# Transformer layer with self-attention, cross-attention, MLP and top-two mixture of experts

A Trainium2 kernel in Tile, and a series of changes to it. Each change is traced through the code, then its result is given.

The attention phase is laid out in Python as numbered steps: `by_query` and `by_key` hold the `maxima` and `weights` matmul groups of each block, and `extra` holds everything else. The loop traces the steps in pairs of one odd and one even step, first the interleaved matmuls of `issue`, then their readers, then the extras with `weighted` sorted last. PE keeps exactly this order through `manual_schedule`, while the other engines may reorder ready work, and the framework derives all semaphores from the order in which accesses are traced. Queries and keys are split into three bf16 parts, regrouped through DRAM into four groups of 32 partitions, and masked by spare rows and, in the diagonal blocks, by accumulating the planes of `eye` or `eye_q` times `tri_q` or `tri_k`; the exponentials land in `wt` tiles that `weighted` consumes. The later phases run the MLP in chunks of four tiles, choose two experts per token and combine all experts in PSUM.

## The inputs

The reference program's inputs, by name, type and shape:

~~~text
L0_attn_hidden_states: float32 [32, 256, 128]
L0_attn_encoder_hidden_states: float32 [1, 256, 128]
L0_attn_scorer_logits: float32 [1, 256]
L0_attn_ln1_g: float32 [128]
L0_attn_ln1_b: float32 [128]
L0_attn_c_attn_w: float32 [128, 384]
L0_attn_c_attn_b: float32 [384]
L0_attn_attn_proj_w: float32 [128, 128]
L0_attn_attn_proj_b: float32 [128]
L0_attn_lnx_g: float32 [128]
L0_attn_lnx_b: float32 [128]
L0_attn_q_attn_w: float32 [128, 128]
L0_attn_q_attn_b: float32 [128]
L0_attn_x_kv_w: float32 [128, 256]
L0_attn_x_kv_b: float32 [256]
L0_attn_x_proj_w: float32 [128, 128]
L0_attn_x_proj_b: float32 [128]
L0_attn_ln2_g: float32 [128]
L0_attn_ln2_b: float32 [128]
L0_attn_fc_w: float32 [128, 512]
L0_attn_fc_b: float32 [512]
L0_attn_mlp_proj_w: float32 [512, 128]
L0_attn_mlp_proj_b: float32 [128]
L0_ffn_gate_w: float32 [128, 8]
L0_ffn_gate_b: float32 [8]
L0_ffn_sw1: float32 [1, 128, 256]
L0_ffn_sb1: float32 [1, 256]
L0_ffn_sw2: float32 [1, 128, 128]
L0_ffn_sb2: float32 [1, 128]
L0_ffn_rw1: float32 [8, 128, 256]
L0_ffn_rb1: float32 [8, 256]
L0_ffn_rw2: float32 [8, 128, 128]
L0_ffn_rb2: float32 [8, 128]
~~~

## The kernel

This version passes the check below.

~~~python
from contextlib import ExitStack
import concourse.bass as bass
import concourse.tile as tile
from concourse import mybir
from concourse._compat import with_exitstack
from concourse.masks import make_identity
F32 = mybir.dt.float32
BF16 = mybir.dt.bfloat16
AF = mybir.ActivationFunctionType
ALU = mybir.AluOpType
AX = mybir.AxisListType
PSUM = bass.MemoryType.PSUM
P = 128
D = 128
S = 256
NH = 16
HD = 8
NG = 4
NJ = 4
FF = 512
NE = 8
EPS = 1e-5
SCALE = HD ** -0.5
NEG = -1e30
LAG = 13
V_BUFS = 4
QK_BUFS = 4
AHEAD = 7
COLS = ["ln1_g", "ln1_b", "lnx_g", "lnx_b", "ln2_g", "ln2_b", "bq", "bk", "bqx", "bkx", "bv", "bvx"]
C_FC = len(COLS)
C_B1 = C_FC + FF // P
NCOL = C_B1 + 2 * (NE + 1)
R_BO, R_BOX, R_BM, R_SC = 0, D, 2 * D, 3 * D
R_GB = R_SC + S
NROW = R_GB + NE
@with_exitstack
def transformer_moe_kernel(ctx: ExitStack, tc: tile.TileContext, ins, out: bass.AP):
    nc = tc.nc
    x_in = ins["x"]
    NT = x_in.shape[0] // P
    NB = NT // 2
    const = ctx.enter_context(tc.tile_pool(name="const", bufs=1))
    h_all = const.tile([P, NT, D], F32, name="h_all")
    xv = x_in.rearrange("(n p) d -> p n d", p=P)
    cols = const.tile([P, NCOL], F32, name="cols")
    nc.scalar.dma_start(out=cols, in_=ins["cols"])
    rows = const.tile([P, NROW], F32, name="rows")
    def weight(name, shape, src, eng):
        t = const.tile(shape, F32, name=name)
        eng.dma_start(out=t, in_=src)
        return t
    wqkv = weight("wqkv", [P, 3 * D], ins["c_attn_w"], nc.scalar)
    nc.scalar.dma_start(out=rows, in_=ins["rows"].partition_broadcast(P))
    wo = weight("wo", [P, D], ins["attn_proj_w"], nc.scalar)
    wox = weight("wox", [P, D], ins["x_proj_w"], nc.scalar)
    wkvx = weight("wkvx", [P, 2 * D], ins["x_kv_w"], nc.scalar)
    enc = weight("enc", [P, 2, D], ins["enc"].rearrange("(n p) d -> p n d", p=P), nc.scalar)
    wqx = weight("wqx", [P, D], ins["q_attn_w"], nc.scalar)
    def col(i):
        return cols[:, i : i + 1]
    c_of = {n: col(i) for i, n in enumerate(COLS)}
    def row(at, n):
        return rows[:, at : at + n]
    ident = const.tile([P, P], F32, name="ident")
    make_identity(nc, ident)
    ident_b = const.tile([P, P], BF16, name="ident_b")
    make_identity(nc, ident_b)
    nhalf = const.tile([P, 4], F32, name="nhalf")
    nc.gpsimd.memset(nhalf, -0.5)
    strips = const.tile([P, 9 * P + 2 * 32], BF16, name="strips")
    eyes = strips[:, 0 : 9 * P].rearrange("p (a n) -> p a n", n=P)
    eye = eyes[:, 0:4, :]
    eye_q = {False: eye, True: eyes[:, 4:9, :]}
    tri_q, tri_k = strips[:, 9 * P : 9 * P + 32], strips[:, 9 * P + 32 : 9 * P + 64]
    q_spare = {cross: const.tile([HD, S], BF16, name=f"q_spare{int(cross)}") for cross in (False, True)}
    k_spare = const.tile([HD, 3, S], BF16, name="k_spare")
    parts = const.tile([1, 3, S], BF16, name="parts")
    mod32 = const.tile([P, 3 * NJ], F32, name="mod32")
    div32 = const.tile([P, 4], F32, name="div32")
    pick = const.tile([P, NJ, P], BF16, name="pick")
    def spares():
        for cross, t in q_spare.items():
            nc.gpsimd.memset(t, 0.0)
            nc.gpsimd.affine_select(out=t, in_=t, compare_op=ALU.is_ge, fill=NEG, base=2 * cross,
                                    pattern=[[1, S]], channel_multiplier=-32)
        nc.gpsimd.memset(q_spare[True][0:1], 1.0)
        nc.gpsimd.memset(k_spare, 0.0)
        first = k_spare[:, 0, :]
        nc.gpsimd.memset(first, 1.0)
        nc.gpsimd.affine_select(out=first, in_=first, compare_op=ALU.is_ge, fill=0.0, base=0,
                                pattern=[[1, S]], channel_multiplier=-32)
        nc.gpsimd.affine_select(out=first, in_=first, compare_op=ALU.is_ge, fill=0.0, base=31,
                                pattern=[[-1, S]], channel_multiplier=32)
    def diagonals():
        nc.gpsimd.memset(strips[0:32], 0.0)
        for t, n, base in ((eye, 4, 0), (eye_q[True], 5, -2)):
            nc.gpsimd.affine_select(out=t[0:32], in_=t[0:32], compare_op=ALU.not_equal, fill=1.0, base=base,
                                    pattern=[[32, n], [-1, P]], channel_multiplier=1)
        for t, m in ((tri_q, 1), (tri_k, -1)):
            nc.gpsimd.affine_select(out=t[0:32], in_=t[0:32], compare_op=ALU.is_ge, fill=NEG, base=0,
                                    pattern=[[-m, 32]], channel_multiplier=m)
        for g in range(1, NG):
            nc.sync.dma_start(out=strips[32 * g : 32 * g + 32], in_=strips[0:32])
    def logit_parts():
        left = const.tile([1, S], F32, name="left")
        nc.vector.tensor_scalar(left, rows[0:1, R_SC : R_SC + S], -3e38, None, ALU.max)
        for i in range(3):
            nc.vector.tensor_copy(parts[:, i, :], left)
            if i < 2:
                nc.vector.tensor_tensor(left, left, parts[:, i, :], ALU.subtract)
    def picks():
        nc.vector.tensor_reduce(
            mod32, ident.rearrange("p (t r) -> p r t", r=32)[:, 0 : 3 * NJ, :], AX.X, ALU.add)
        nc.vector.tensor_reduce(div32, ident.rearrange("p (t r) -> p t r", r=32), AX.X, ALU.add)
        pick_j = const.tile([P, NJ], F32, name="pick_j")
        nc.vector.tensor_reduce(pick_j, mod32.rearrange("p (t j) -> p j t", j=NJ), AX.X, ALU.add)
        nc.vector.tensor_copy(pick, pick_j.unsqueeze(2).to_broadcast([P, NJ, P]))
    bqs = const.tile([P, 2], F32, name="bqs")
    nc.vector.tensor_scalar(bqs[:, 0:1], c_of["bq"], SCALE, None, ALU.mult)
    nc.vector.tensor_scalar(bqs[:, 1:2], c_of["bqx"], SCALE, None, ALU.mult)
    ps = ctx.enter_context(tc.tile_pool(name="ps", bufs=8, space=PSUM))
    def bank(name):
        return ps.tile([P, 512], F32, tag="ps", name=name)
    out_bias = {cross: const.tile([P, 1, D], F32, name=f"out_bias{int(cross)}") for cross in (False, True)}
    def out_biases():
        for cross, name, w, at in ((False, "bv", wo, R_BO), (True, "bvx", wox, R_BOX)):
            wide = const.tile([P, P], F32, name=f"{name}_wide")
            nc.vector.tensor_copy(wide, c_of[name].to_broadcast([P, P]))
            pb = bank("pb")
            nc.tensor.matmul(pb[:, 0:D], lhsT=wide, rhs=w, start=True, stop=True)
            nc.vector.tensor_tensor(out_bias[cross][:, 0, :], pb[:, 0:D], row(at, D), ALU.add)
    def moments(pool, srcs, tag):
        n = len(srcs)
        st = pool.tile([P, n, 6], F32, tag=f"st{tag}", name="st")
        mv = pool.tile([P, n, 2], F32, tag=f"mv{tag}", name="mv")
        for i, s in enumerate(srcs):
            nc.vector.bn_stats(st[:, i, :], s)
            nc.vector.bn_aggr(mv[:, i, :], st[:, i, :])
        return mv
    def rsqrt(pool, mv, mul, add, tag):
        n = mv.shape[1]
        r = pool.tile([P, n], F32, tag=f"r{tag}", name="r")
        nc.gpsimd.tensor_scalar(r, mv[:, :, 1], mul, add, ALU.mult, ALU.add)
        nc.gpsimd.tensor_tensor(r, r, nhalf[:, 0:n], ALU.pow)
        return r
    def normed(dst, src, mv, r, i):
        nc.vector.tensor_scalar(dst, src, mv[:, i, 0:1], r[:, i : i + 1], ALU.subtract, ALU.mult)
    with ExitStack() as actx:
        wk = actx.enter_context(tc.tile_pool(name="wk", bufs=3))
        wl = actx.enter_context(tc.tile_pool(name="wl", bufs=5))
        wtp = actx.enter_context(tc.tile_pool(name="wtp", bufs=22))
        kx = actx.enter_context(tc.tile_pool(name="kx", bufs=1))
        dram = actx.enter_context(tc.tile_pool(name="dram", bufs=1, space=bass.MemoryType.DRAM))
        def transposed(srcs, g, b, dst):
            pt = bank("pt_x")
            for i, s in enumerate(srcs):
                nc.tensor.transpose(pt[:, i * P : (i + 1) * P], s, ident)
            n = len(srcs) * P
            if g is None:
                nc.scalar.copy(dst, pt[:, 0:n])
            else:
                nc.scalar.activation(dst, pt[:, 0:n], AF.Identity, bias=b, scale=g)
        def query_rows(name):
            return dram.tile([NJ, 32, 4, S], BF16, name=name)
        def key_rows(name):
            return dram.tile([NJ, 32, 4, 3, S], BF16, name=name)
        q_rows = {cross: [query_rows(f"q{int(cross)}{i}") for i in range(QK_BUFS)] for cross in (False, True)}
        k_rows = [key_rows(f"k{i}") for i in range(QK_BUFS)]
        kx_rows = key_rows("kx")
        def fill_spare(d, src):
            n = len(src.shape) - 1
            if n == 1:
                to = d.rearrange("c (g d) i t -> d (c g) i t", d=HD)[:, :, 3, :]
                nc.sync.dma_start(out=to, in_=src.unsqueeze(1).to_broadcast([HD, NJ * NG, S]))
            else:
                to = d.rearrange("c (g d) i j t -> d (c g) i (j t)", d=HD)[:, :, 3, :]
                nc.sync.dma_start(out=to, in_=src.rearrange("d j t -> d (j t)").unsqueeze(1).to_broadcast([HD, NJ * NG, 3 * S]))
        def projected(*todo):
            n = len(todo)
            pq = bank("pq")
            for i, (w, xT, _, _, _) in enumerate(todo):
                nc.tensor.matmul(pq[:, i * S : i * S + S], lhsT=w, rhs=xT, start=True, stop=True)
            x = wk.tile([P, n, S], F32, tag="qk", name="qk", bufs=2)
            for i, (_, _, bias, scale, _) in enumerate(todo):
                nc.scalar.activation(x[:, i, :], pq[:, i * S : i * S + S], AF.Identity, bias=bias, scale=scale)
            p = wk.tile([P, n, 3, S], BF16, tag="qkp", name="qkp", bufs=2)
            nc.gpsimd.tensor_copy(p[:, :, 0, :], x)
            nc.gpsimd.tensor_tensor(x, x, p[:, :, 0, :], ALU.subtract)
            nc.gpsimd.tensor_copy(p[:, :, 1, :], x)
            nc.gpsimd.tensor_tensor(p[:, :, 2, :], x, p[:, :, 1, :], ALU.subtract)
            for i, (_, _, _, _, d) in enumerate(todo):
                if len(d.shape) == 4:
                    nc.sync.dma_start(out=d.rearrange("c m i t -> (c m) i t")[:, 0:3, :], in_=p[:, i])
                else:
                    nc.sync.dma_start(
                        out=d.rearrange("c m i j t -> (c m) i (j t)")[:, 0:3, :],
                        in_=p[:, i].rearrange("p j t -> p (j t)").unsqueeze(1).to_broadcast([P, 3, 3 * S]))
        def load_queries(t, d):
            nc.sync.dma_start(out=t, in_=d.rearrange("c m i t -> (m i) c t"))
        def load_keys(t, d):
            nc.sync.dma_start(out=t.rearrange("p c j t -> p c (j t)"), in_=d.rearrange("c m i j t -> (m i) c (j t)"))
        qs = {cross: [kx.tile([P, NJ, S], BF16, name=f"qs{int(cross)}{i}") for i in range(QK_BUFS)]
              for cross in (False, True)}
        krs = [kx.tile([P, NJ, 3, S], BF16, name=f"kr{i}") for i in range(QK_BUFS)]
        krx = kx.tile([P, NJ, 3, S], BF16, name="krx")
        WINDOW = (0, 32, 82, 114)
        VW = 164
        def of_heads(t, n):
            return t.rearrange("p s (j x) -> p s j x", x=41)[:, :, :, 0:n]
        def values(w, xT, dst):
            pv = bank("pv")
            for t in range(2):
                nc.tensor.matmul(pv[:, t * D : (t + 1) * D], lhsT=xT[:, t * P : (t + 1) * P], rhs=w,
                                 start=True, stop=True)
            for t in range(2):
                nc.scalar.copy(of_heads(dst[:, t], HD),
                               pv[:, t * D : (t + 1) * D].rearrange("p (s j d) -> p s j d", j=NJ, d=HD))
        v_pads = [kx.tile([P, 2, NG, VW], F32, name=f"vpad{i}") for i in range(V_BUFS)]
        v_cross = kx.tile([P, 2, NG, VW], F32, name="vpadx")
        def value_frame(t):
            nc.vector.memset(t, 0.0)
            for kb in range(2):
                nc.vector.memset(of_heads(t[:, kb], HD + 1)[:, :, :, HD : HD + 1], 1.0)
        mps = {}
        for cross in (False, True):
            for qb in range(2):
                for i in range(2):
                    mps[cross, qb, i] = kx.tile([P, NG, 32], BF16, name=f"mparts{int(cross)}{qb}{i}")
        def max_frames(cross):
            for qb in range(2):
                for i in range(2):
                    nc.gpsimd.memset(mps[cross, qb, i], 0.0)
        encT = kx.tile([P, S], F32, name="encT")
        def encoder_rows():
            fill_spare(kx_rows, k_spare)
            to = kx_rows.rearrange("c (g d) i j t -> d (c g) i (j t)", d=HD)[0:1, :, 3, :]
            nc.sync.dma_start(out=to, in_=parts.rearrange("d j t -> d (j t)").unsqueeze(1).to_broadcast([1, NJ * NG, 3 * S]))
        def encoder_turned():
            transposed([enc[:, 0, :], enc[:, 1, :]], None, None, encT)
        def encoder_keys():
            projected((wkvx[:, 0:D], encT, c_of["bkx"], 1.0, kx_rows))
            load_keys(krx, kx_rows)
        def encoder_values():
            value_frame(v_cross)
            values(wkvx[:, D : 2 * D], encT, v_cross)
        held = {}
        def take(key, x):
            assert key not in held, key
            held[key] = x
        def give(key, x):
            assert held.pop(key) is x
        class Attention:
            def __init__(self, b, cross):
                self.b, self.cross = b, cross
                self.hs = [h_all[:, 2 * b + t, :] for t in range(2)]
                self.ms, self.mp, self.wts, self.avs, self.done = {}, {}, {}, {}, 0
            def load(self):
                self.x = wl.tile([P, 2, D], F32, tag="x", name="x")
                nc.sync.dma_start(out=self.x, in_=xv[:, 2 * self.b : 2 * self.b + 2, :])
            def spares(self):
                i = self.b % QK_BUFS
                fill_spare(q_rows[self.cross][i], q_spare[self.cross])
                if not self.cross:
                    fill_spare(k_rows[i], k_spare)
            def normed_in(self):
                self.xn = wk.tile([P, 2, D], F32, tag="xn", name="xn")
                if self.cross:
                    mv = moments(wk, self.hs, "a")
                    r = rsqrt(wk, mv, 1.0, EPS, "a")
                    for t in range(2):
                        normed(self.xn[:, t, :], self.hs[t], mv, r, t)
                else:
                    xs = [self.x[:, t, :] for t in range(2)]
                    mv = moments(wk, xs, "a")
                    r1 = rsqrt(wk, mv, 1.0, EPS, "a")
                    r2 = rsqrt(wk, mv, 1.0 + EPS, EPS * EPS, "b")
                    for t in range(2):
                        normed(self.xn[:, t, :], xs[t], mv, r2, t)
                        normed(self.hs[t], xs[t], mv, r1, t)
            def biased(self):
                h = h_all[:, 2 * self.b : 2 * self.b + 2, :]
                nc.gpsimd.tensor_tensor(h, h, out_bias[self.cross].to_broadcast([P, 2, D]), ALU.add)
            def turned(self):
                self.xT = wk.tile([P, S], F32, tag="xT", name="xT")
                n = "lnx" if self.cross else "ln1"
                transposed([self.xn[:, 0, :], self.xn[:, 1, :]], c_of[n + "_g"], c_of[n + "_b"], self.xT)
            def projections(self):
                i = self.b % QK_BUFS
                take(("qs", self.cross, i), self)
                self.qs = qs[self.cross][i]
                dq = q_rows[self.cross][i]
                if self.cross:
                    projected((wqx, self.xT, bqs[:, 1:2], SCALE, dq))
                    load_queries(self.qs, dq)
                    self.kr, self.vp = krx, v_cross
                    return
                take(("kr", i), self)
                self.kr = krs[i]
                projected((wqkv[:, 0:D], self.xT, bqs[:, 0:1], SCALE, dq),
                          (wqkv[:, D : 2 * D], self.xT, c_of["bk"], 1.0, k_rows[i]))
                load_queries(self.qs, dq)
                load_keys(self.kr, k_rows[i])
            def values(self):
                take(("v", self.b % V_BUFS), self)
                self.vp = v_pads[self.b % V_BUFS]
                if self.b < V_BUFS:
                    value_frame(self.vp)
                values(wqkv[:, 2 * D : 3 * D], self.xT, self.vp)
            def query_halves(self):
                out = []
                for qb in range(2):
                    n = 4 if qb == 0 and not self.cross else 2
                    out += [(qb, range(j, j + n), gp) for j in range(0, NJ, n) for gp in range(2)]
                return out
            def maxima(self, qb, js, gp):
                nk = S if qb else (P + 2 if self.cross else P)
                n = len(js)
                if qb not in self.ms:
                    self.ms[qb] = wl.tile([P, NG, NJ], F32, tag="m", name="m")
                m = self.ms[qb]
                work, tiles = {}, []
                for g in (2 * gp, 2 * gp + 1):
                    st = slice(32 * g, 32 * g + 32)
                    t3 = bank("sc")[:, 0 : n * nk].rearrange("p (c k) -> p c k", k=nk)
                    tiles.append((g, t3))
                    todo = [(nk, t3[:, c, :], self.qs[st, j, qb * P : qb * P + P], self.kr[st, j, part, 0:nk],
                             (c, part) == (0, 0)) for c, j in enumerate(js) for part in range(3)]
                    for a in range(5 if self.cross and not qb else 4):
                        k0 = qb * P + 32 * a
                        w = min(32, nk - k0)
                        todo.append((n * w, t3[:, :, k0 : k0 + w], eye_q[self.cross][st, a, :],
                                     tri_q[st, 0:w].unsqueeze(1).to_broadcast([32, n, w]), False))
                    work[g] = todo
                def after():
                    for g, t3 in tiles:
                        nc.vector.tensor_reduce(m[:, g, js[0] : js[0] + n], t3, AX.X, ALU.max, negate=True)
                return work, after
            def split(self, qb):
                m = self.ms[qb]
                mp = self.mp[qb] = mps[self.cross, qb, self.b % 2]
                r = wk.tile([P, NG, NJ], F32, tag="mr", name="mr")
                for i in range(3):
                    p = mp[:, :, NJ * i : NJ * i + NJ]
                    nc.gpsimd.tensor_copy(p, m if i == 0 else r)
                    if i < 2:
                        nc.gpsimd.tensor_tensor(r, m if i == 0 else r, p, ALU.subtract)
            def turned_maxima(self, qb):
                if qb == 0:
                    self.mT = wl.tile([P, S], BF16, tag="mT", name="mT")
                pt = ps.tile([P, P], BF16, tag="ps", name="pt_m")
                nc.tensor.transpose(pt, self.mp[qb].rearrange("p g r -> p (g r)"), ident_b)
                nc.scalar.copy(self.mT[:, qb * P : qb * P + P], pt)
            def key_halves(self):
                out = []
                for kb in range(2):
                    n = 4 if kb and not self.cross else 2
                    out += [(kb, range(j, j + n), gp) for j in range(0, NJ, n) for gp in range(2)]
                return out
            def queries(self, kb):
                q0 = 0 if kb == 0 else (P - 2 if self.cross else P)
                return q0, S - q0
            def weights(self, kb, js, gp):
                q0, nq = self.queries(kb)
                n = len(js)
                work, tiles = {}, []
                for g in (2 * gp, 2 * gp + 1):
                    st = slice(32 * g, 32 * g + 32)
                    t = bank("st")[:, 0 : n * nq]
                    t3 = t.rearrange("p (c q) -> p c q", q=nq)
                    tiles.append((g, t))
                    todo = []
                    for c, j in enumerate(js):
                        for part in range(3):
                            todo.append((nq, t3[:, c, :], self.kr[st, j, part, kb * P : kb * P + P],
                                         self.qs[st, j, q0:S], (c, part) == (0, 0)))
                        todo.append((nq, t3[:, c, :], pick[st, j, :], self.mT[st, q0:S], False))
                    for a in range(4):
                        at = 32 * a - (2 if self.cross and kb == 0 else 0)
                        skip = max(0, -at)
                        w = 32 - skip
                        todo.append((n * w, t3[:, :, at + skip : at + 32], eye[st, a, :],
                                     tri_k[st, skip:32].unsqueeze(1).to_broadcast([32, n, w]), False))
                    work[g] = todo
                def after():
                    for g, t in tiles:
                        w = wtp.tile([P, 512], F32, tag="wt", name="wt")
                        nc.scalar.activation(w[:, 0 : n * nq], t, AF.Exp)
                        for c, j in enumerate(js):
                            self.wts[kb, g, j] = w[:, c * nq : (c + 1) * nq]
                    self.done += 1
                    if self.done == len(self.key_halves()):
                        give(("qs", self.cross, self.b % QK_BUFS), self)
                        if not self.cross:
                            give(("kr", self.b % QK_BUFS), self)
                return work, after
            def weighted(self, qb):
                av = bank("av")[:, 0:S].rearrange("p (h q) -> p h q", h=2)
                todo = []
                for kb in range(2):
                    at, _ = self.queries(kb)
                    q0 = max(at, qb * P)
                    n = (qb + 1) * P - q0
                    if n > 0:
                        todo += [(kb, j, g, q0 - qb * P, q0 - at, n) for j in range(NJ) for g in range(NG)]
                for i, (kb, j, g, to, q, n) in enumerate(todo):
                    nc.tensor.matmul(
                        av[32 * g : 32 * g + 32, j // 2, to : to + n],
                        lhsT=self.vp[:, kb, g, WINDOW[j] : WINDOW[j] + 32], rhs=self.wts[kb, g, j][:, q : q + n],
                        start=i < NG, stop=i >= len(todo) - NG, skip_group_check=True)
                avs = self.avs[qb] = wk.tile([P, 2, P], F32, tag="avs", name="avs", bufs=6)
                nc.scalar.copy(avs, av)
                if qb:
                    self.wts = {}
                    if not self.cross:
                        give(("v", self.b % V_BUFS), self)
            def back(self):
                pa = bank("pa").rearrange("p (t h r) -> p t h r", t=2, h=2)
                for t in range(2):
                    for h in range(2):
                        nc.tensor.transpose(pa[:, t, h, :], self.avs[t][:, h, :], ident)
                rec = wk.tile([P, 2, 2, NG, 2], F32, tag="rec", name="rec")
                self.a = wk.tile([P, 2, NG, NJ, HD], F32, tag="a", name="a")
                for t in range(2):
                    of = pa[:, t].rearrange("p h (s r) -> p h s r", r=32)[:, :, :, 0:18].rearrange(
                        "p h s (j x) -> p h s j x", x=9)
                    nc.vector.reciprocal(rec[:, t], of[:, :, :, :, HD])
                    nc.vector.tensor_tensor(self.a[:, t].rearrange("p s (h j) d -> p h s j d", h=2), of[:, :, :, :, 0:HD],
                                            rec[:, t].unsqueeze(4).to_broadcast([P, 2, NG, 2, HD]), ALU.mult)
            def turned_back(self):
                pt = bank("pt_a")
                for t in range(2):
                    nc.tensor.transpose(pt[:, t * P : t * P + P],
                                        self.a[:, t].rearrange("p s j d -> p (s j d)"), ident)
                self.aT = wk.tile([P, S], F32, tag="aT", name="aT")
                nc.scalar.copy(self.aT, pt[:, 0:S])
            def joined(self):
                po = bank("po")
                for t in range(2):
                    nc.tensor.matmul(po[:, t * D : t * D + D], lhsT=self.aT[:, t * P : t * P + P],
                                     rhs=wox if self.cross else wo, start=True, stop=True)
                nc.vector.tensor_tensor(h_all[:, 2 * self.b : 2 * self.b + 2, :],
                                        po[:, 0 : 2 * D].rearrange("p (t d) -> p t d", t=2),
                                        h_all[:, 2 * self.b : 2 * self.b + 2, :], ALU.add)
        def issue(*works):
            todo = {}
            for w in works:
                for g, t in w.items():
                    todo.setdefault(g, []).extend(t)
            done = dict.fromkeys(todo, 0)
            while todo:
                g = min(todo, key=lambda g: done[g])
                cost, dst, lhsT, rhs, start = todo[g].pop(0)
                done[g] += cost + 8
                nc.tensor.matmul(dst, lhsT=lhsT, rhs=rhs, start=start, stop=False, skip_group_check=True)
                if not todo[g]:
                    del todo[g]
        pairs = [(Attention(b, False), Attention(b, True)) for b in range(NB)]
        extra, filled = {}, {}
        def on(step, f, *args):
            extra.setdefault(step, []).append((f, args))
        def full(step, cost, f, *args):
            e = step + step % 2
            if filled.get(e, 0) + cost > 1.9 and filled.get(e + 2, 0) < filled.get(e, 0):
                e += 2
            filled[e] = filled.get(e, 0) + cost
            on(e, f, *args)
            return e
        by_query, by_key, first, free = {}, {}, {}, {}
        at = begun = ended = 0
        cross = True
        while ended < NB:
            ready = ended < begun and first[ended] <= at
            cross = begun == NB or (ready and not cross) or begun - ended == AHEAD
            if cross:
                x = pairs[ended][1]
                at = max(at, first[ended])
                ended += 1
            else:
                x = pairs[begun][0]
                begun += 1
            at = max(at, *(free.get((x.cross, what, x.b % n), at) for what, n in (("qk", QK_BUFS), ("v", V_BUFS))))
            at += at % 2
            halves, keys = x.query_halves(), x.key_halves()
            s = at
            at += len(halves)
            if not x.cross:
                on(s - 22, x.load)
            on(s - 18, x.normed_in)
            if x.b < QK_BUFS:
                on(s - 17, x.spares)
            on(s + 2, x.biased)
            e = full(s - 14, 0.35, x.turned)
            e = full(e + 2, 0.5 if x.cross else 0.9, x.projections)
            assert e <= s - 8, (e, s)
            if not x.cross:
                full(e + 2, 0.55, x.values)
            for i, h in enumerate(halves):
                by_query[s + i] = (x, h)
            for qb in range(2):
                last = s + max(i for i, h in enumerate(halves) if h[0] == qb)
                on(last + 1, x.split, qb)
                e = full(last + 3, 0.13, x.turned_maxima, qb)
                assert e < s + LAG
            for i, h in enumerate(keys):
                by_key[s + LAG + i] = (x, h)
            end = s + LAG + len(keys)
            free[x.cross, "qk", x.b % QK_BUFS] = end + 14
            half = end if x.cross else s + LAG + sum(h[0] == 0 for h in keys)
            e = full(half + 1, 1.2 if x.cross else 0.9, x.weighted, 0)
            e = full(max(e, end + 1), 1.8, x.weighted, 1)
            free[x.cross, "v", x.b % V_BUFS] = e + 12
            e = full(e + 2, 0.5, x.back)
            e = full(e + 2, 0.25, x.turned_back)
            e = full(e + 2, 0.6, x.joined)
            first[x.b] = e + 20
        on(-18, spares)
        on(-15, diagonals)
        on(-13, max_frames, False)
        on(-11, picks)
        on(-9, out_biases)
        full(-5, 0.5, encoder_turned)
        on(-5, logit_parts)
        on(-4, encoder_rows)
        full(-2, 0.5, encoder_keys)
        full(0, 0.5, encoder_values)
        on(2, max_frames, True)
        with tc.manual_schedule(engines={mybir.EngineType.PE}):
            s = min(extra) // 2 * 2 - 1
            while s <= max(extra):
                works = []
                for t in (s, s + 1):
                    works += [x.maxima(*h) for x, h in [by_query[t]]] if t in by_query else []
                    works += [x.weights(*h) for x, h in [by_key[t]]] if t in by_key else []
                issue(*[w for w, _ in works])
                for _, after in works:
                    after()
                for f, args in sorted(extra.get(s, []) + extra.get(s + 1, []),
                                      key=lambda e: e[0].__name__ == "weighted"):
                    f(*args)
                s += 2
    late = ctx.enter_context(tc.tile_pool(name="late", bufs=1))
    x_all = late.tile([P, NT, D], F32, name="x_all")
    wfc = late.tile([P, FF], F32, name="wfc")
    nc.sync.dma_start(out=wfc, in_=ins["fc_w"])
    wmlp = late.tile([P, FF // P, D], F32, name="wmlp")
    nc.sync.dma_start(out=wmlp, in_=ins["mlp_proj_w"].rearrange("(c p) d -> p c d", p=P))
    wgate = late.tile([P, NE], F32, name="wgate")
    nc.sync.dma_start(out=wgate, in_=ins["gate_w"])
    for i in range(0, NT, 8):
        nc.sync.dma_start(out=x_all[:, i : i + 8, :], in_=xv[:, i : i + 8, :])
    w1 = late.tile([P, NE + 1, 2 * D], F32, name="w1")
    w2 = late.tile([P, NE + 1, D], F32, name="w2")
    nc.sync.dma_start(out=w1[:, 0:NE, :], in_=ins["rw1"].rearrange("e d f -> d e f"))
    nc.sync.dma_start(out=w1[:, NE, :], in_=ins["sw1"])
    nc.sync.dma_start(out=w2[:, 0:NE, :], in_=ins["rw2"].rearrange("e f d -> f e d"))
    nc.sync.dma_start(out=w2[:, NE, :], in_=ins["sw2"])
    xnT = h_all.rearrange("p n d -> p (n d)")
    lg = late.tile([P, NT, NE], F32, name="lg")
    CH = 4
    NCH = NT // CH
    cwp = late.tile([P, NT, 32], BF16, name="cwp")
    nc.gpsimd.memset(cwp, 0.0)
    nc.gpsimd.memset(cwp[:, :, 3 * NE : 3 * NE + 1], 1.0)
    rank = late.tile([P, NE], F32, name="rank")
    for e in range(NE):
        nc.gpsimd.memset(rank[:, e : e + 1], float(NE - e))
    sel_e = late.tile([P, NE], F32, name="sel_e")
    nc.vector.tensor_reduce(
        sel_e, ident.rearrange("p (t r) -> p r t", r=32)[:, 0:NE, :], AX.X, ALU.add)
    for i in range(1, 3):
        more = late.tile([P, NE], F32, name=f"sel_{i}")
        nc.vector.tensor_reduce(
            more, ident.rearrange("p (t r) -> p r t", r=32)[:, NE * i : NE * i + NE, :], AX.X, ALU.add)
        nc.vector.tensor_tensor(sel_e, sel_e, more, ALU.add)
    sel = late.tile([P, NE, P], BF16, name="sel")
    nc.vector.tensor_copy(sel, sel_e.unsqueeze(2).to_broadcast([P, NE, P]))
    bias2 = late.tile([P, D], F32, name="bias2")
    nc.gpsimd.memset(bias2, 0.0)
    for t in range(4):
        for i in range(3):
            at = 32 * t + NE * i
            nc.sync.dma_start(out=bias2[at : at + NE, :], in_=ins["rb2"])
        nc.sync.dma_start(out=bias2[32 * t + 3 * NE : 32 * t + 3 * NE + 1, :], in_=ins["sb2"])
    bias3 = late.tile([P, 3, D], BF16, name="bias3")
    def in_parts(eng, dst, src):
        for i in range(3):
            eng.tensor_copy(dst[i], src)
            if i < 2:
                eng.tensor_tensor(src, src, dst[i], ALU.subtract)
    in_parts(nc.gpsimd, [bias3[:, i, :] for i in range(3)], bias2)
    GC = 4
    def choose(pool, k):
        n = GC * CH
        t0 = k * n
        def big_t(name):
            return pool.tile([P, n, NE], F32, tag=name, name=name)
        def small_t(name):
            return pool.tile([P, n], F32, tag=name, name=name)
        def bc(a):
            return a.unsqueeze(2).to_broadcast([P, n, NE])
        rank_b = rank.unsqueeze(1).to_broadcast([P, n, NE])
        def first_of(src, mx, name):
            at = big_t(f"at{name}")
            nc.vector.tensor_tensor(at, src, bc(mx), ALU.is_equal)
            nc.vector.tensor_tensor(at, at, rank_b, ALU.mult)
            top = small_t(f"top{name}")
            nc.vector.tensor_reduce(top, at, AX.X, ALU.max)
            one = big_t(f"one{name}")
            nc.vector.tensor_tensor(one, at, bc(top), ALU.is_equal)
            return one
        l = lg[:, t0 : t0 + n, :]
        mx1 = small_t("mx1")
        nc.vector.tensor_reduce(mx1, l, AX.X, ALU.max)
        pr = big_t("pr")
        nc.vector.tensor_tensor(pr, l, bc(mx1), ALU.subtract)
        nc.scalar.activation(pr, pr, AF.Exp)
        yield
        den = small_t("den")
        nc.vector.tensor_reduce(den, pr, AX.X, ALU.add)
        nc.vector.reciprocal(den, den)
        nc.vector.tensor_tensor(pr, pr, bc(den), ALU.mult)
        yield
        one1 = first_of(l, mx1, "1")
        yield
        rest = big_t("rest")
        nc.vector.scalar_tensor_tensor(rest, one1, NEG, l, ALU.mult, ALU.add)
        mx2 = small_t("mx2")
        nc.vector.tensor_reduce(mx2, rest, AX.X, ALU.max)
        yield
        one2 = first_of(rest, mx2, "2")
        nc.vector.tensor_tensor(one1, one1, one2, ALU.add)
        nc.vector.tensor_tensor(pr, pr, one1, ALU.mult)
        yield
        in_parts(nc.vector, [cwp[:, t0 : t0 + n, NE * i : NE * i + NE] for i in range(3)], pr)
    ch_ = ctx.enter_context(tc.tile_pool(name="choose", bufs=1))
    with ExitStack() as mctx:
        wk = mctx.enter_context(tc.tile_pool(name="wkm", bufs=3))
        gp_ = mctx.enter_context(tc.tile_pool(name="gelu", bufs=3))
        def shift(mv, r, tag):
            s = wk.tile([P, CH], F32, tag=f"s{tag}", name="s")
            nc.gpsimd.tensor_tensor(s, mv[:, :, 0], r, ALU.mult)
            nc.gpsimd.tensor_scalar(s, s, -1.0, None, ALU.mult)
            return s
        def tiles_of(t):
            return [t[:, i, :] for i in range(CH)]
        class Chunk:
            def __init__(self, c):
                self.c = c
                self.sl = slice(c * CH, c * CH + CH)
                self.hs = h_all[:, self.sl, :]
                self.xs = x_all[:, self.sl, :]
            def wide(self, name, bufs):
                return wk.tile([P, CH, D], F32, tag=name, name=name, bufs=bufs)
            def stats_in(self):
                mv = moments(wk, tiles_of(self.hs), "a")
                self.r = rsqrt(wk, mv, 1.0, EPS, "a")
                self.s = shift(mv, self.r, "a")
                self.xn = self.wide("xn", 2)
            def norm_in(self, i):
                nc.scalar.activation(self.xn[:, i, :], self.hs[:, i, :], AF.Identity,
                                     bias=self.s[:, i : i + 1], scale=self.r[:, i : i + 1])
            def residual(self):
                self.h3 = self.wide("h3", 6)
                nc.gpsimd.tensor_tensor(self.h3, self.hs, row(R_BM, D).unsqueeze(1).to_broadcast([P, CH, D]), ALU.add)
            def turned(self):
                pt = bank("pt")
                for i in range(CH):
                    nc.tensor.transpose(pt[:, i * P : (i + 1) * P], self.xn[:, i, :], ident)
                self.xT = wk.tile([P, CH * P], F32, tag="xT", name="xT")
                nc.scalar.activation(self.xT, pt, AF.Identity, bias=c_of["ln2_b"], scale=c_of["ln2_g"])
            def up(self, f):
                if f == 0:
                    self.g = gp_.tile([P, FF // P, CH * P], F32, tag="g", name="g")
                pf = bank("pf")
                nc.tensor.matmul(pf, lhsT=wfc[:, f * P : (f + 1) * P], rhs=self.xT, start=True, stop=True)
                nc.scalar.activation(self.g[:, f, :], pf, AF.Gelu_apprx_tanh, bias=col(C_FC + f))
            def down(self):
                po = bank("po").rearrange("p (i d) -> p i d", d=D)
                for i in range(CH):
                    for f in range(FF // P):
                        nc.tensor.matmul(po[:, i, :], lhsT=self.g[:, f, i * P : (i + 1) * P], rhs=wmlp[:, f, :],
                                         start=f == 0, stop=f == FF // P - 1)
                nc.vector.tensor_tensor(self.h3, po, self.h3, ALU.add)
                mv = moments(wk, tiles_of(self.h3), "b")
                self.r = rsqrt(wk, mv, 1.0, EPS, "b")
                self.s = shift(mv, self.r, "b")
            def norm_out(self, i):
                nc.scalar.activation(self.h3[:, i, :], self.h3[:, i, :], AF.Identity,
                                     bias=self.s[:, i : i + 1], scale=self.r[:, i : i + 1])
            def add(self):
                nc.gpsimd.tensor_tensor(self.xs, self.xs, self.h3, ALU.add)
            def stats_again(self):
                self.mv = moments(wk, tiles_of(self.xs), "c")
                self.r = rsqrt(wk, self.mv, 1.0, EPS, "c")
            def norm_again(self):
                self.xm = self.wide("xm", 2)
                for i in range(CH):
                    normed(self.xm[:, i, :], self.xs[:, i, :], self.mv, self.r, i)
            def turned_again(self):
                pt = bank("pt")
                for i in range(CH):
                    nc.tensor.transpose(pt[:, i * P : (i + 1) * P], self.xm[:, i, :], ident)
                nc.scalar.copy(xnT[:, self.c * CH * P : (self.c + 1) * CH * P], pt)
            def gate(self):
                pg = bank("pg")[:, 0 : CH * NE].rearrange("p (i e) -> p i e", e=NE)
                for i in range(CH):
                    t = self.c * CH + i
                    nc.tensor.matmul(pg[:, i, :], lhsT=xnT[:, t * P : (t + 1) * P], rhs=wgate, start=True, stop=True)
                nc.vector.tensor_tensor(
                    lg[:, self.sl, :], pg, row(R_GB, NE).unsqueeze(1).to_broadcast([P, CH, NE]), ALU.add)
        pieces = [(7, "norm_again"), (0, "stats_in")]
        for f in range(FF // P):
            pieces += [(3, "up", f), (1, "norm_in", f)]
        pieces += [(1, "residual"), (2, "turned"), (6, "stats_again"), (7, "turned_again")]
        pieces += [(5, "norm_out", i) for i in range(CH)]
        pieces += [(5, "add"), (4, "down"), (8, "gate")]
        chunks = [Chunk(c) for c in range(NCH)]
        chosen = [choose(ch_, k) for k in range(NCH // GC)]
        E = mybir.EngineType
        with tc.manual_schedule(engines={E.PE, E.Activation, E.DVE, E.Pool}):
            for s in range(NCH + 8):
                for at, piece, *args in pieces:
                    if 0 <= s - at < NCH:
                        getattr(chunks[s - at], piece)(*args)
                if s >= GC + 8:
                    next(chosen[0], None)
    hp = ctx.enter_context(tc.tile_pool(name="hp", bufs=2))
    wk = ctx.enter_context(tc.tile_pool(name="wke", bufs=3))
    ov = out.rearrange("(n p) d -> p n d", p=P)
    def experts(c):
        rhs = xnT[:, c * CH * P : (c + 1) * CH * P]
        pw = ps.tile([P, P], BF16, tag="ps", name="pw")
        nc.tensor.transpose(pw, cwp[:, c * CH : (c + 1) * CH, :].rearrange("p t r -> p (t r)"), ident_b)
        cwd = wk.tile([P, CH, P], BF16, tag="cwd", name="cwd")
        nc.vector.tensor_tensor(
            cwd, pw.unsqueeze(1).to_broadcast([P, CH, P]),
            div32.unsqueeze(2).to_broadcast([P, CH, P]), ALU.mult)
        h = hp.tile([P, NE + 1, CH * P], F32, tag="h", name="h")
        for e in range(NE + 1):
            pa = bank("pa")
            pb = bank("pb")
            nc.tensor.matmul(pa, lhsT=w1[:, e, 0:D], rhs=rhs, start=True, stop=True)
            nc.tensor.matmul(pb, lhsT=w1[:, e, D : 2 * D], rhs=rhs, start=True, stop=True)
            sa = wk.tile([P, CH * P], F32, tag="sa", name="sa")
            nc.scalar.activation(sa, pa, AF.Silu, bias=col(C_B1 + 2 * e))
            nc.vector.scalar_tensor_tensor(h[:, e, :], pb, col(C_B1 + 2 * e + 1), sa, ALU.add, ALU.mult)
            if e < NE:
                pc = bank("pc")
                nc.tensor.matmul(pc, lhsT=sel[:, e, :], rhs=cwd.rearrange("p t q -> p (t q)"),
                                 start=True, stop=True)
                nc.vector.tensor_tensor(h[:, e, :], h[:, e, :], pc, ALU.mult)
        yield
        po = bank("po").rearrange("p (i d) -> p i d", d=D)
        for i in range(CH):
            for e in range(NE + 1):
                nc.tensor.matmul(po[:, i, :], lhsT=h[:, e, i * P : (i + 1) * P], rhs=w2[:, e, :],
                                 start=e == 0, stop=False)
            for j in range(3):
                nc.tensor.matmul(po[:, i, :], lhsT=cwd[:, i, :], rhs=bias3[:, j, :], start=False, stop=j == 2)
        mv = moments(wk, [po[:, i, :] for i in range(CH)], "d")
        r = rsqrt(wk, mv, 1.0, EPS, "d")
        y = wk.tile([P, CH, D], F32, tag="y", name="y")
        for i in range(CH):
            normed(y[:, i, :], po[:, i, :], mv, r, i)
        nc.gpsimd.tensor_tensor(y, y, x_all[:, c * CH : (c + 1) * CH, :], ALU.add)
        nc.sync.dma_start(out=ov[:, c * CH : (c + 1) * CH, :], in_=y)
    for _ in chosen[0]:
        pass
    running, c = [], 0
    while c < NCH or running:
        if c < NCH:
            if c % GC == 1 and c // GC + 1 < NCH // GC:
                for _ in chosen[c // GC + 1]:
                    pass
            running.append(experts(c))
            c += 1
        running = [s for s in running if next(s, "end") != "end"]
def kernel(**inputs):
    import numpy as np
    import concourse.bacc as bacc
    from concourse.bass_utils import run_bass_kernel_spmd
    a = {k.replace("L0_attn_", "").replace("L0_ffn_", ""): np.asarray(v) for k, v in inputs.items()}
    shape = a["hidden_states"].shape
    def halves(b):
        return [b[..., i : i + P].reshape(-1, P) for i in range(0, b.shape[-1], P)]
    turn = np.arange(D).reshape(NG, NJ, HD).transpose(1, 0, 2).reshape(-1)
    turn_w = {"c_attn": 2, "q_attn": 1, "x_kv": 1}
    for n, k in turn_w.items():
        order = np.concatenate([i * D + turn for i in range(k)] + [np.arange(k * D, a[n + "_b"].shape[-1])])
        a[n + "_w"], a[n + "_b"] = a[n + "_w"][:, order], a[n + "_b"][order]
    qkv_b, kvx_b = halves(a["c_attn_b"]), halves(a["x_kv_b"])
    named = {n: a[n].reshape(1, P) for n in COLS if n in a}
    named |= {"bq": qkv_b[0], "bk": qkv_b[1], "bqx": a["q_attn_b"].reshape(1, P), "bkx": kvx_b[0], "bv": qkv_b[2], "bvx": kvx_b[1]}
    packed = [named[n] for n in COLS] + halves(a["fc_b"])
    b1 = np.concatenate([a["rb1"], a["sb1"]])
    packed.append(b1.reshape(2 * (NE + 1), P))
    rows = [a["attn_proj_b"], a["x_proj_b"], a["mlp_proj_b"], a["scorer_logits"], a["gate_b"]]
    given = {
        "x": a["hidden_states"].reshape(-1, D),
        "enc": a["encoder_hidden_states"].reshape(-1, D),
        "cols": np.concatenate(packed).T,
        "rows": np.concatenate([r.reshape(-1) for r in rows]),
        "sw1": a["sw1"][0],
        "sw2": a["sw2"][0],
        "sb2": a["sb2"],
    }
    for n in ("c_attn_w", "attn_proj_w", "q_attn_w", "x_kv_w", "x_proj_w", "fc_w", "mlp_proj_w", "gate_w",
              "rw1", "rw2", "rb2"):
        given[n] = a[n]
    nc = bacc.Bacc("TRN2", target_bir_lowering=False, num_devices=1)
    arrays, ins = {}, {}
    for name, v in given.items():
        v = np.ascontiguousarray(v)
        arrays[f"in_{name}_dram"] = v
        ins[name] = nc.dram_tensor(f"in_{name}_dram", v.shape, mybir.dt.from_np(v.dtype), kind="ExternalInput").ap()
    o = nc.dram_tensor("out_dram", given["x"].shape, F32, kind="ExternalOutput").ap()
    with tile.TileContext(nc) as tc:
        transformer_moe_kernel(tc, ins, o)
    r = run_bass_kernel_spmd(nc, [arrays], core_ids=[0])
    return r.results[0]["out_dram"].reshape(shape)
~~~

## The check

Each version is built for the chip and then run in the instruction-level simulator with its race detector on. The run must end, and the outputs must be finite and agree with the reference within bounds. A version can fail by a data race (a PSUM bank conflict among them), a semaphore race, a deadlock, NaN or inf, wrong values, a read of memory that it has not written, or a refusal by the build. The simulator fills memory that was never written with NaN and refuses most reads of bytes that still belong to an earlier tile. Tile gives a tile its slot at its first write; tiles of one tag take their slots in the order in which the code first writes them, while other ready work may be reordered; a deadlock over slots is found when the kernel is built.

## Change 1, to the kernel above

~~~diff
--- before.py
+++ after.py
@@ -67,11 +67,11 @@
     make_identity(nc, ident_b)
     nhalf = const.tile([P, 4], F32, name="nhalf")
     nc.gpsimd.memset(nhalf, -0.5)
-    strips = const.tile([P, 9 * P + 2 * 32], BF16, name="strips")
-    eyes = strips[:, 0 : 9 * P].rearrange("p (a n) -> p a n", n=P)
-    eye = eyes[:, 0:4, :]
-    eye_q = {False: eye, True: eyes[:, 4:9, :]}
-    tri_q, tri_k = strips[:, 9 * P : 9 * P + 32], strips[:, 9 * P + 32 : 9 * P + 64]
+    strips = const.tile([P, 4 + 5, P], BF16, name="strips")
+    tris = const.tile([P, 2, 32], BF16, name="tris")
+    eye = strips[:, 0:4, :]
+    eye_q = {False: eye, True: strips[:, 4:9, :]}
+    tri_q, tri_k = tris[:, 0, :], tris[:, 1, :]
     q_spare = {cross: const.tile([HD, S], BF16, name=f"q_spare{int(cross)}") for cross in (False, True)}
     k_spare = const.tile([HD, 3, S], BF16, name="k_spare")
     parts = const.tile([1, 3, S], BF16, name="parts")
@@ -93,14 +93,16 @@
                                 pattern=[[-1, S]], channel_multiplier=32)
     def diagonals():
         nc.gpsimd.memset(strips[0:32], 0.0)
+        nc.gpsimd.memset(tris[0:32], 0.0)
         for t, n, base in ((eye, 4, 0), (eye_q[True], 5, -2)):
             nc.gpsimd.affine_select(out=t[0:32], in_=t[0:32], compare_op=ALU.not_equal, fill=1.0, base=base,
                                     pattern=[[32, n], [-1, P]], channel_multiplier=1)
         for t, m in ((tri_q, 1), (tri_k, -1)):
             nc.gpsimd.affine_select(out=t[0:32], in_=t[0:32], compare_op=ALU.is_ge, fill=NEG, base=0,
                                     pattern=[[-m, 32]], channel_multiplier=m)
-        for g in range(1, NG):
-            nc.sync.dma_start(out=strips[32 * g : 32 * g + 32], in_=strips[0:32])
+        for t in (strips, tris):
+            for g in range(1, NG):
+                nc.scalar.dma_start(out=t[32 * g : 32 * g + 32], in_=t[0:32])
     def logit_parts():
         left = const.tile([1, S], F32, name="left")
         nc.vector.tensor_scalar(left, rows[0:1, R_SC : R_SC + S], -3e38, None, ALU.max)
@@ -488,7 +490,7 @@
             on(s - 18, x.normed_in)
             if x.b < QK_BUFS:
                 on(s - 17, x.spares)
-            on(s + 2, x.biased)
+            on(s - 2, x.biased)
             e = full(s - 14, 0.35, x.turned)
             e = full(e + 2, 0.5 if x.cross else 0.9, x.projections)
             assert e <= s - 8, (e, s)
~~~

The change splits `strips` into a three-dimensional `strips` and a new `tris`, clears and replicates both with copies on the scalar queue, and moves `biased` from `s + 2` to `s - 2`. Two things are to be checked: whether `biased` still follows every read and write of `hs` in `normed_in`, and whether `tris` and `strips` are fully written on all four partition groups before `maxima` and `weights` read them.

`normed_in` is registered by `on(s - 18, x.normed_in)` and `biased` now by `on(s - 2, x.biased)`. `s` is even and steps are traced in pairs, so `biased` comes eight pairs later. By then the self block has written `hs` through `normed(self.hs[t], xs[t], mv, r1, t)`, and the cross block has read it through `moments` and `normed`; the framework makes the Pool add wait for those accesses. Its other input, `out_bias`, is traced at -9, ahead of the first `biased` at -2. `first[x.b] = e + 20` puts the cross `normed_in` at least two steps after the self `joined`, so it sees the complete sum.

Both `strips[0:32]` and `tris[0:32]` are cleared before any `affine_select` reads them. The loop `for t in (strips, tris)` then issues six copies, three per tile, which fill partitions 32 to 127 from the finished rows. This is traced at step -15; the first `maxima` stands at step 0 and the first `weights` at 13. `a` reaches 3 in `eye` and 4 in the five planes `strips[:, 4:9, :]`.

Verdict: it passes the check.

Result: the version passed the check.

## Change 2, on top of change 1

~~~diff
--- before.py
+++ after.py
@@ -93,7 +93,6 @@
                                 pattern=[[-1, S]], channel_multiplier=32)
     def diagonals():
         nc.gpsimd.memset(strips[0:32], 0.0)
-        nc.gpsimd.memset(tris[0:32], 0.0)
         for t, n, base in ((eye, 4, 0), (eye_q[True], 5, -2)):
             nc.gpsimd.affine_select(out=t[0:32], in_=t[0:32], compare_op=ALU.not_equal, fill=1.0, base=base,
                                     pattern=[[32, n], [-1, P]], channel_multiplier=1)
~~~

The change removes the `memset` of `tris[0:32]` from `diagonals`, leaving the two `affine_select` calls and the copies to the other partition groups. Two things are to be checked: whether every element that `affine_select` passes through from `in_=t` in `tri_q` and `tri_k` has been written earlier, and whether the mask values that `maxima` and `weights` multiply in are exactly zero or `NEG`.

`diagonals` now begins with `nc.gpsimd.memset(strips[0:32], 0.0)`, and `strips` holds only the nine eye planes. `tri_q` and `tri_k` are views of `tris`, a separate tile whose first access is the `affine_select` with `in_=t[0:32]`. For `tri_q` the condition is p - i >= 0 over 32 × 32 elements: 496 receive `NEG`, and 528, the diagonal included, pass through from `in_`. No line has written these 528, so the instruction reads unwritten bytes of `tris`; `tri_k` does the same for i >= p.

The masks are meant to hold 0 or `NEG`. Only the 496 filled entries of each triangle have a defined value; the others keep whatever the memory held, and the three copies carry them to the other groups. `maxima` and `weights` stream these rows against `eye`, so unmasked logits on the diagonal blocks would gain arbitrary numbers on a chip as well. The read inside `affine_select`, traced at step -15, is the first access that goes wrong.

Verdict: it reads memory that it has not written, or goes out of bounds.

Result: the version read memory that it had not written, or went out of bounds.

~~~text
RuntimeError: Attempt to read data for sbuf tensor tris_88 (id: 19) accessed memory that's uninitialized
~~~

## Change 3, to the kernel above

~~~diff
--- before.py
+++ after.py
@@ -118,9 +118,9 @@
     bqs = const.tile([P, 2], F32, name="bqs")
     nc.vector.tensor_scalar(bqs[:, 0:1], c_of["bq"], SCALE, None, ALU.mult)
     nc.vector.tensor_scalar(bqs[:, 1:2], c_of["bqx"], SCALE, None, ALU.mult)
-    ps = ctx.enter_context(tc.tile_pool(name="ps", bufs=8, space=PSUM))
-    def bank(name):
-        return ps.tile([P, 512], F32, tag="ps", name=name)
+    rings = {}
+    def bank(name, dtype=F32, n=512):
+        return rings["ps"].tile([P, n], dtype, tag="ps", name=name)
     out_bias = {cross: const.tile([P, 1, D], F32, name=f"out_bias{int(cross)}") for cross in (False, True)}
     def out_biases():
         for cross, name, w, at in ((False, "bv", wo, R_BO), (True, "bvx", wox, R_BOX)):
@@ -146,9 +146,11 @@
     def normed(dst, src, mv, r, i):
         nc.vector.tensor_scalar(dst, src, mv[:, i, 0:1], r[:, i : i + 1], ALU.subtract, ALU.mult)
     with ExitStack() as actx:
+        rings["sc"] = actx.enter_context(tc.tile_pool(name="ps_sc", bufs=2, space=PSUM))
+        rings["ps"] = actx.enter_context(tc.tile_pool(name="ps_a", bufs=4, space=PSUM))
         wk = actx.enter_context(tc.tile_pool(name="wk", bufs=3))
         wl = actx.enter_context(tc.tile_pool(name="wl", bufs=5))
-        wtp = actx.enter_context(tc.tile_pool(name="wtp", bufs=22))
+        wtp = actx.enter_context(tc.tile_pool(name="wtp", bufs=1))
         kx = actx.enter_context(tc.tile_pool(name="kx", bufs=1))
         dram = actx.enter_context(tc.tile_pool(name="dram", bufs=1, space=bass.MemoryType.DRAM))
         def transposed(srcs, g, b, dst):
@@ -276,7 +278,8 @@
                     r2 = rsqrt(wk, mv, 1.0 + EPS, EPS * EPS, "b")
                     for t in range(2):
                         normed(self.xn[:, t, :], xs[t], mv, r2, t)
-                        normed(self.hs[t], xs[t], mv, r1, t)
+                        nc.gpsimd.tensor_scalar(self.hs[t], xs[t], mv[:, t, 0:1], r1[:, t : t + 1],
+                                                ALU.subtract, ALU.mult)
             def biased(self):
                 h = h_all[:, 2 * self.b : 2 * self.b + 2, :]
                 nc.gpsimd.tensor_tensor(h, h, out_bias[self.cross].to_broadcast([P, 2, D]), ALU.add)
@@ -347,7 +350,7 @@
             def turned_maxima(self, qb):
                 if qb == 0:
                     self.mT = wl.tile([P, S], BF16, tag="mT", name="mT")
-                pt = ps.tile([P, P], BF16, tag="ps", name="pt_m")
+                pt = bank("pt_m", BF16, P)
                 nc.tensor.transpose(pt, self.mp[qb].rearrange("p g r -> p (g r)"), ident_b)
                 nc.scalar.copy(self.mT[:, qb * P : qb * P + P], pt)
             def key_halves(self):
@@ -383,7 +386,8 @@
                     work[g] = todo
                 def after():
                     for g, t in tiles:
-                        w = wtp.tile([P, 512], F32, tag="wt", name="wt")
+                        cols, bufs = (512, 18) if n * nq > 260 else (260, 8)
+                        w = wtp.tile([P, cols], F32, tag=f"wt{cols}", name="wt", bufs=bufs)
                         nc.scalar.activation(w[:, 0 : n * nq], t, AF.Exp)
                         for c, j in enumerate(js):
                             self.wts[kb, g, j] = w[:, c * nq : (c + 1) * nq]
@@ -538,6 +542,7 @@
                                       key=lambda e: e[0].__name__ == "weighted"):
                     f(*args)
                 s += 2
+    rings["ps"] = ctx.enter_context(tc.tile_pool(name="ps", bufs=8, space=PSUM))
     late = ctx.enter_context(tc.tile_pool(name="late", bufs=1))
     x_all = late.tile([P, NT, D], F32, name="x_all")
     wfc = late.tile([P, FF], F32, name="wfc")
@@ -729,7 +734,7 @@
     ov = out.rearrange("(n p) d -> p n d", p=P)
     def experts(c):
         rhs = xnT[:, c * CH * P : (c + 1) * CH * P]
-        pw = ps.tile([P, P], BF16, tag="ps", name="pw")
+        pw = bank("pw", BF16, P)
         nc.tensor.transpose(pw, cwp[:, c * CH : (c + 1) * CH, :].rearrange("p t r -> p (t r)"), ident_b)
         cwd = wk.tile([P, CH, P], BF16, tag="cwd", name="cwd")
         nc.vector.tensor_tensor(
~~~

The change gives attention its own PSUM pools, opens the eight-bank `ps` afterwards, splits the `wt` tiles into two tags, and moves the `hs` normalisation to Pool. Two things are to be checked: whether the PE order always lets `wt512`, `wt260` and the four `ps_a` slots be released before they are needed again, and whether `ps` reuses banks only after every `ps_a` tile is released.

Each `weights` call makes two `wt` tiles. A self block has six key halves of 512 columns, so 12 `wt512`; a cross block has four of 512 and four of 260, so 8 `wt512` and 8 `wt260`. `weighted` 1 frees them, and `full` moves a `weighted` call by at most two steps. A self block's comes by `end + 3`, with 12 + 8 `wt512` asked for; a cross block's before a self block by `end + 5`, with 8 + 12. Two `Exp`s then wait, holding two banks, while `weighted`, last in that same pair, uses the other two; the readers of the extras before it need no `wt` slot and may pass the waiting `Exp`s. Between cross blocks `end + 1` carries at most a `joined` of 0.6, and 0.6 + 1.2 is under 1.9, so `weighted` 1 lands on `end + 3`: 16 `wt512`, 8 `wt260`. `issue` keeps one open tile per `g`, four for four slots.

`ps_sc` holds no tile. `ps` is entered after the `actx` block, with every `ps_a` reader already traced, and its first writers wait for those releases. `bank` looks up `rings["ps"]` at each call.

Verdict: it passes the check.

Result: the version passed the check.
